# A change to a kernel

A Trainium2 kernel in Tile for eight cores. Each change is traced through the code before it is run; then its result is given, and at the end why.

## The inputs

From the reference program:

~~~python
kernel_name = 'mk_seq_preln_d2_jaxref_r4_616591'
~~~

The reference program's inputs, by name, type and shape, before any split over the cores:

~~~text
L0_attn_x: bfloat16 [4, 512, 1024]
L0_ffn_W_base: bfloat16 [1024, 1024]
L0_ffn_b_base: bfloat16 [1024]
L0_ffn_W_gate: bfloat16 [8, 1024]
L0_ffn_A: bfloat16 [8, 16, 1024]
L0_ffn_B: bfloat16 [8, 1024, 16]
L1_attn_wq_a: bfloat16 [256, 1024]
L1_attn_q_a_ln_w: bfloat16 [256]
L1_attn_wq_b: bfloat16 [4096, 256]
L1_attn_wkv_a: bfloat16 [128, 1024]
L1_attn_kv_a_ln_w: bfloat16 [64]
L1_attn_wkv_b: bfloat16 [6144, 64]
L1_attn_wo: bfloat16 [1024, 4096]
L1_ffn_W: bfloat16 [1024, 1024]
L1_ffn_b: bfloat16 [1024]
L1_ffn_A: bfloat16 [8, 16, 1024]
L1_ffn_B: bfloat16 [8, 1024, 16]
L1_ffn_router_W: bfloat16 [8, 1024]
L1_ffn_router_b: bfloat16 [8]
~~~

## The kernel

This version passes the check below.

~~~python
import contextlib
import math
import ml_dtypes
import numpy as np
import concourse.bass as bass
from concourse import mybir
from concourse.libnrt import PhysicalAddress
from concourse.replica_groups import get_dma_mask_from_physical, logical_to_physical_core_id
BF = mybir.dt.bfloat16
FH = mybir.dt.float16
F32 = mybir.dt.float32
I32 = mybir.dt.int32
ACT = mybir.ActivationFunctionType
ALU = mybir.AluOpType
AX = mybir.AxisListType
C4 = 11
GROUP = [list(range(8))]
SM_SCALE = 128 ** -0.5 * (0.1 * math.log(128.0) + 1.0) ** 2
W8 = ("core_a", "core_b", "hbm")
def input_shard_spec():
    return {
        "L0_ffn_W_base": (W8, None),
        "L0_ffn_W_gate": (None, W8),
        "L0_ffn_A": (None, None, W8),
        "L0_ffn_B": (None, W8, None),
        "L1_attn_wq_a": (None, W8),
        "L1_attn_wkv_a": (None, W8),
        "L1_attn_wq_b": (W8, None),
        "L1_attn_wkv_b": (W8, None),
        "L1_attn_wo": (None, W8),
        "L1_ffn_W": (W8, None),
        "L1_ffn_A": (None, None, W8),
        "L1_ffn_B": (None, W8, None),
        "L1_ffn_router_W": (None, W8),
    }
def _rope_tables():
    dim, base, factor = 64, 10000.0, 128.0
    def corr(r):
        return dim * math.log(2048 / (r * 2 * math.pi)) / (2 * math.log(base))
    low = max(math.floor(corr(32.0)), 0)
    high = min(math.ceil(corr(1.0)), dim - 1)
    hi = high + 0.001 if low == high else float(high)
    ramp = np.clip((np.arange(dim // 2, dtype=np.float32) - low) / (hi - low), 0.0, 1.0)
    keep = 1.0 - ramp
    extra = 1.0 / base ** (np.arange(0, dim, 2, dtype=np.float32) / dim)
    inv = extra / factor * (1.0 - keep) + extra * keep
    fr = np.outer(np.arange(512, dtype=np.float32), inv)
    emb = np.concatenate([fr, fr], -1)
    return np.cos(emb).astype(np.float32), np.sin(emb).astype(np.float32)
def _tables():
    p = np.arange(128)
    pairs = [(n, m) for n in range(4) for m in range(n, 4)]
    selg = np.zeros((128, 10, 64), np.float32)
    for k, (n, m) in enumerate(pairs):
        for lh in range(2):
            for c in {n * 4 + m, m * 4 + n}:
                selg[lh * 64:(lh + 1) * 64, k, lh * 32 + c] = 1.0
    perm = np.zeros((64, 64), np.float32)
    for j in range(32):
        perm[2 * j, j] = 1.0
        perm[2 * j + 1, j + 32] = 1.0
    rot = np.concatenate([-perm[:, 32:], perm[:, :32]], 1)
    pm = np.zeros((128, 192), np.float32)
    pm[:64, :64] = np.eye(64)
    pm[64:, 64:128] = perm
    pm[64:, 128:] = rot
    cb = np.concatenate([np.eye(128), pm, selg.reshape(128, 640)], 1).astype(ml_dtypes.bfloat16)
    m64 = np.zeros((128, 4, 16), np.float32)
    par = np.zeros((128, 128), np.float32)
    for i in range(128):
        h, q = i // 16, i % 16
        m64[i, h // 2, q] = 1.0
        par[i, (h % 2) * 64:(h % 2) * 64 + 64] = 1.0
    selr = np.zeros((128, 16), np.float32)
    selr[p, p % 16] = 1.0
    ch = np.concatenate([np.eye(128), m64.reshape(128, 64), par, selr], 1).astype(np.float16)
    pair = np.zeros((128, 128), np.float32)
    pair[p, p % 64] = 0.5
    pair[p, p % 64 + 64] = 0.5
    i2 = np.zeros((128, 2), np.float32)
    i2[:2] = np.eye(2)
    cf = np.concatenate([pair, i2], 1).astype(np.float32)
    cos, sin = _rope_tables()
    pf = np.zeros((8, 128, 386), np.float32)
    mk = np.zeros((8, 128, 128), np.float32)
    q = p % 16
    for r in range(8):
        pos = np.tile(8 * np.arange(64) + r, 2)
        pf[r, :64, 0:128] = 1.0
        pf[r, 64:, 0:128] = cos[pos].T
        pf[r, :64, 128:256] = sin[pos].T
        pf[r, 64:, 128:256] = sin[pos].T
        pf[r, :, 256:320] = cos[pos]
        pf[r, :, 320:384] = sin[pos]
        inr = ((pos >= 179) & (pos < 511)).astype(np.float32)
        for n2 in range(2):
            pf[r, n2 * 64:(n2 + 1) * 64, 384 + n2] = inr[:64]
        for rk in range(8):
            for ck in range(16):
                bad = (ck > q) | ((ck == q) & (rk > r))
                mk[r, :, rk * 16 + ck] = np.where(bad, 1e30, 0.0)
    return cb, ch, cf, pf, mk.astype(ml_dtypes.bfloat16)
def kernel(tc, ins, outs):
    nc = tc.nc
    out = outs[0]
    pid = nc.partition_id()
    cb_np, ch_np, cf_np, pf_np, mk_np = _tables()
    cb_d, ch_d, cf_d = nc.inline_tensor(cb_np, "tab_cb"), nc.inline_tensor(ch_np, "tab_ch"), nc.inline_tensor(cf_np, "tab_cf")
    pf_d, mk_d = nc.inline_tensor(pf_np, "tab_pf"), nc.inline_tensor(mk_np, "tab_mk")
    V, S, G, T = nc.vector, nc.scalar, nc.gpsimd, nc.tensor
    def bc(ap, shape):
        return ap.to_broadcast(shape)
    with tc.sbuf_pool(name="keep", bufs=1) as kp, tc.psum_pool(name="ps", bufs=2) as ps, \
            tc.sbuf_pool(name="wk", bufs=2) as wk:
        def ps_s():
            return ps.tile([128, 512], F32, name="s", tag="s", bufs=3)
        def ps_a(shape, dt):
            return ps.tile(shape, dt, name="a", tag="a")
        def ps_o(shape, dt=F32):
            return ps.tile(shape, dt, name="o", tag="o", bufs=1)
        def ps_f(shape, dt=F32):
            return ps.tile(shape, dt, name="f", tag="f", bufs=2)
        def c4(dt, cols, name):
            return wk.tile([128, cols], dt, name=name, tag="c4", bufs=C4)
        gr = kp.tile([128, 1024], FH, name="gr")
        w0 = kp.tile([128, 8, 1288], BF, name="w0")
        qa = kp.tile([128, 8, 448], BF, name="qa")
        wq = kp.tile([128, 8, 2, 768], FH, name="wq")
        wov = kp.tile([128, 8, 2, 1024], FH, name="wov")
        w1 = kp.tile([128, 8, 1288], BF, name="w1")
        kall = kp.tile([128, 2, 8, 128], FH, name="kall")
        rall = kp.tile([2, 2, 8, 8], F32, name="rall")
        e16 = kp.tile([128, 8192], BF, name="e16")
        won = e16[:, 0:4096].rearrange("p (b v) -> p b v", b=8)
        woT = e16[:, 4096:8192].rearrange("p (h d) -> p h d", h=4)
        yall = [e16[:].rearrange("p (r d) -> p r d", r=8),
                wq[:].rearrange("p r a f -> p (r a f)")[:, 0:8192].bitcast(BF).rearrange("p (r d) -> p r d", r=8)]
        kp2 = [gr[:].rearrange("p (a k) -> p a k", a=8), w0[:].rearrange("p r f -> p (r f)")[:, 4096:5120].bitcast(FH).rearrange("p (a k) -> p a k", a=8)]
        oT = w0[:].rearrange("p r f -> p (r f)")[:, 0:4096].bitcast(FH).rearrange("p (t h k) -> p t h k", t=2, h=16)
        cb = kp.tile([128, 960], BF, name="cb")
        ch = kp.tile([128, 336], FH, name="ch")
        cf = kp.tile([128, 130], F32, name="cf")
        pf = kp.tile([128, 386], F32, name="pf")
        mk = kp.tile([128, 128], BF, name="mk")
        x = kp.tile([128, 2, 1024], F32, name="x")
        idb, pmx, selg = cb[:, 0:128], cb[:, 128:320], cb[:, 320:960].rearrange("p (k c) -> p k c", k=10)
        idh, m64, par = ch[:, 0:128], ch[:, 128:192], ch[:, 192:320]
        selr, pairm, id2 = ch[:, 320:336], cf[:, 0:128], cf[0:2, 128:130]
        cosq, sinq, cosk, sink = pf[:, 0:128], pf[:, 128:256], pf[:, 256:320], pf[:, 320:384]
        def rsqrt(dst, src, eps, k):
            q_ = wk.tile([128, 4, 4], F32, name="rsq", bufs=6)
            v, y, a, z = (q_[:, j, 0:k] for j in range(4))
            V.tensor_scalar(v, src, eps, 256.0, op0=ALU.add, op1=ALU.mult)
            V.tensor_scalar(y.bitcast(I32), v.bitcast(I32), -0.5, 1597463007.0, op0=ALU.mult, op1=ALU.add)
            for src_, dst_, cst in ((y, z, 3.0), (z, dst, 12.0)):
                if k == 1:
                    V.scalar_tensor_tensor(a, v, src_, src_, op0=ALU.mult, op1=ALU.mult)
                else:
                    V.tensor_tensor(a, v, src_, op=ALU.mult)
                    V.tensor_tensor(a, a, src_, op=ALU.mult)
                V.scalar_tensor_tensor(dst_, a, cst, src_, op0=ALU.subtract, op1=ALU.mult)
        with tc.collective(replica_groups=GROUP, sems=14,
                           shared_outs=[t[:] for t in (gr, w0, qa, wq, wov, w1, kall, rall, e16)]) as cc:
            sems = list(cc.sems)
            def bcast(k, dst, src, pat):
                inc = cc.remote_dma_broadcast_einops(dst, src, remote_sem=sems[k], repeat=pat)
                cc.wait_inc(sems[k], inc, acquire=[dst])
            xA = c4(BF, 2048, "xA")[:].rearrange("p (n l) -> p n l", n=4)
            xB = c4(BF, 2048, "xB")[:].rearrange("p (t l) -> p t l", t=2)
            xv = ins["L0_attn_x"].rearrange("b (c r) l -> r c b l", r=8)[bass.ds(pid, 1)].rearrange("o c b l -> (o c) b l")
            for lh in range(2):
                (nc.sync, nc.scalar)[lh].dma_start(out=xA[lh * 64:(lh + 1) * 64], in_=xv[:, :, lh * 512:(lh + 1) * 512])
            warm = kp.tile([1, 1], F32, name="warm")
            G.memset(warm[:], 0.0)
            S.activation(warm[:], warm[:], ACT.Exp)
            nc.sync.dma_start(out=cf[:], in_=cf_d[:, :])
            nc.sync.dma_start(out=cb[:], in_=cb_d[:, :])
            nc.sync.dma_start(out=ch[:], in_=ch_d[:, :])
            n0 = c4(BF, 1664, "n0")
            n1 = c4(BF, 1536, "n1")
            n2_ = c4(BF, 2048, "n2")
            W0n, A0n, B0n, qan, kan = n0[:, 0:1024], n0[:, 1024:1152], n0[:, 1152:1280], n0[:, 1280:1536], n0[:, 1536:1664]
            W1n, A1n, B1n, gn = n1[:, 0:1024], n1[:, 1024:1152], n1[:, 1152:1280], n1[0:8, 1280:1536]
            qbn, qrhs, wvn = n2_[:, 0:1024], n2_[:, 1024:1792], n2_[:, 1792:2048]
            qan, gn = qan.rearrange("p (b d) -> p b d", b=2), gn.rearrange("p (b d) -> p b d", b=2)
            qbn, qrhs, wvn = qbn.rearrange("p (h d) -> p h d", h=4), qrhs.rearrange("p (h d) -> p h d", h=4), wvn.rearrange("p (h d) -> p h d", h=4)
            nc.sync.dma_start(out=W0n, in_=ins["L0_ffn_W_base"][:, :])
            nc.sync.dma_start(out=A0n, in_=ins["L0_ffn_A"].rearrange("e r d -> (e r) d"))
            nc.sync.dma_start(out=gn[:, 0], in_=ins["L0_ffn_W_gate"][:, :])
            nc.sync.dma_start(out=gn[:, 1], in_=ins["L1_ffn_router_W"][:, :])
            xvt = xv.rearrange("c (t n) l -> c n t l", n=2)
            for k in range(2):
                nc.sync.dma_start(out=xB[k * 64:(k + 1) * 64], in_=xvt[:, k])
            G.memset(qrhs, 0.0)
            wkvb = ins["L1_attn_wkv_b"].rearrange("(h p) d -> p h d", p=192)
            nc.sync.dma_start(out=qrhs[0:64, :, 0:64], in_=wkvb[0:64])
            nc.sync.dma_start(out=wvn, in_=wkvb[64:192])
            qw16 = kp.tile([128, 2], BF, name="qw16")
            nc.sync.dma_start(out=qw16[:], in_=ins["L1_attn_q_a_ln_w"].rearrange("(b p) -> p b", p=128))
            nc.sync.dma_start(out=won, in_=ins["L1_attn_wo"].rearrange("(b p) v -> p b v", p=128))
            bia = kp.tile([1, 2, 1024], BF, name="bia")
            nc.sync.dma_start(out=bia[:, 0], in_=ins["L0_ffn_b_base"][:].unsqueeze(0))
            nc.sync.dma_start(out=bia[:, 1], in_=ins["L1_ffn_b"][:].unsqueeze(0))
            nc.sync.dma_start(out=pf[:], in_=pf_d[bass.ds(pid, 1)].rearrange("o p f -> (o p) f"))
            nc.sync.dma_start(out=mk[:], in_=mk_d[bass.ds(pid, 1)].rearrange("o p f -> (o p) f"))
            kw16 = kp.tile([128, 64], BF, name="kw16")
            nc.sync.dma_start(out=kw16[:], in_=ins["L1_attn_kv_a_ln_w"][:].unsqueeze(0).to_broadcast([128, 64]))
            rb16 = kp.tile([2, 8], BF, name="rb16")
            nc.sync.dma_start(out=rb16[:], in_=ins["L1_ffn_router_b"][:].unsqueeze(0).to_broadcast([2, 8]))
            nc.sync.dma_start(out=W1n, in_=ins["L1_ffn_W"][:, :])
            nc.sync.dma_start(out=A1n, in_=ins["L1_ffn_A"].rearrange("e r d -> (e r) d"))
            nc.sync.dma_start(out=B1n.rearrange("p (e r) -> p e r", e=8), in_=ins["L1_ffn_B"].rearrange("e o r -> o e r"))
            rb8 = kp.tile([2, 8], F32, name="rb8")
            G.tensor_scalar(rb8[:], rb16[:], 0.125, None, op0=ALU.mult)
            win = kp.tile([128, 2], FH, name="win")
            G.tensor_copy(win[:], pf[:, 384:386])
            for h in range(4):
                G.tensor_copy(qrhs[64:128, h, 64:192], pmx[64:128, 64:192])
            ones = kp.tile([1, 128], BF, name="ones")
            G.memset(ones[:], 1.0)
            lhz = kall[:].rearrange("p t r k -> p (t r k)")[:, 0:512]
            V.memset(lhz, 0.0)
            def keep_warm(n, src):
                pz = ps_s()
                for _ in range(n):
                    T.matmul(pz[:], src[:, 0:128], src, start=True, stop=True, skip_group_check=True)
            keep_warm(12, lhz)
            ET = mybir.EngineType
            whole = contextlib.ExitStack()
            whole.enter_context(tc.manual_schedule(engines={ET.Pool}))
            early = contextlib.ExitStack()
            early.enter_context(tc.manual_schedule(engines={ET.PE}))
            st = wk.tile([128, 4, 6], F32, name="st", bufs=1)
            mv = wk.tile([128, 4, 2], F32, name="mv", bufs=1)
            me = wk.tile([128, 4, 2], F32, name="me", bufs=1)
            jk = wk.tile([128, 512], FH, name="jk", tag="pp", bufs=4)
            for n in (2, 3):
                S.activation(jk[:], xA[:, n], ACT.Identity, scale=1.0 / 512, accum_out=me[:, n, 0:1])
                S.activation(jk[:], xA[:, n], ACT.Square, scale=512.0 ** -0.5, accum_out=me[:, n, 1:2])
            nc.scalar.dma_start(out=B0n.rearrange("p (e r) -> p e r", e=8), in_=ins["L0_ffn_B"].rearrange("e o r -> o e r"))
            nc.scalar.dma_start(out=qan, in_=ins["L1_attn_wq_a"].rearrange("(b p) d -> p b d", p=128))
            nc.scalar.dma_start(out=kan, in_=ins["L1_attn_wkv_a"][:, :])
            nc.scalar.dma_start(out=qbn, in_=ins["L1_attn_wq_b"].rearrange("(h p) d -> p h d", p=128))
            for n in range(2):
                V.bn_stats(st[:, n], xA[:, n])
                V.bn_aggr(mv[:, n], st[:, n])
            V.tensor_copy(me[:, 0:2, 0], mv[:, 0:2, 0])
            V.tensor_tensor(me[:, 0:2, 1], mv[:, 0:2, 0], mv[:, 0:2, 0], op=ALU.mult)
            V.tensor_tensor(me[:, 0:2, 1], me[:, 0:2, 1], mv[:, 0:2, 1], op=ALU.add)
            pst = ps_o([128, 8])
            T.matmul(pst[:], pairm, me[:].rearrange("p n k -> p (n k)"), start=True, stop=True)
            keep_warm(7, cb[:, 320:832])
            mr = wk.tile([128, 4, 2], F32, name="mr", bufs=1)
            V.tensor_copy(mr[:], pst[:].rearrange("p (n k) -> p n k", k=2))
            m2 = wk.tile([128, 4], F32, name="m2", bufs=1)
            V.tensor_tensor(m2[:], mr[:, :, 0], mr[:, :, 0], op=ALU.mult)
            V.tensor_tensor(m2[:], mr[:, :, 1], m2[:], op=ALU.subtract)
            rsqrt(mr[:, :, 1], m2[:], 1e-5, 4)
            V.scalar_tensor_tensor(m2[:], mr[:, :, 0], -1.0, mr[:, :, 1], op0=ALU.mult, op1=ALU.mult)
            hA = c4(FH, 2048, "hA")[:].rearrange("p (n l) -> p n l", n=4)
            psg = ps_o([64, 512])
            prods = []
            for n in range(3, -1, -1):
                w = 4 - n
                if n < 2:
                    S.activation(hA[:, n], xA[:, n], ACT.Identity, scale=mr[:, n, 1:2], bias=m2[:, n:n + 1])
                else:
                    V.tensor_scalar(hA[:, n], xA[:, n], mr[:, n, 0:1], mr[:, n, 1:2], op0=ALU.subtract, op1=ALU.mult)
                prod = c4(FH, 2048, "prod")[:].rearrange("p (j l) -> p j l", j=4)
                for j0 in range(0, w, 2):
                    j1 = min(j0 + 2, w) if n == 0 else w
                    if j0 < 2 or n == 0:
                        (G if n == 3 else V).tensor_tensor(prod[:, j0:j1], bc(hA[:, n:n + 1], [128, j1 - j0, 512]), hA[:, n + j0:n + j1], op=ALU.mult)
                base = sum(4 - j for j in range(n))
                prods.append([(selg[:, base + j], prod[:, j]) for j in range(w)])
            early.close()
            early.enter_context(tc.manual_schedule(engines={ET.PE, ET.DVE, ET.Activation}))
            mms = prods[1] + prods[2] + prods[0] + prods[3]
            for k, (sel_, prod_) in enumerate(mms):
                T.matmul(psg[:], sel_, prod_, start=(k == 0), stop=(k == 9))
            gs = wk.tile([128, 1024], FH, name="gs", tag="pp", bufs=4)
            for lh in range(2):
                S.activation(gs[0:16, lh * 512:(lh + 1) * 512], psg[lh * 32:lh * 32 + 16], ACT.Copy, scale=512.0 ** -0.5)
            bcast(0, gr[:], gs[0:16, :], "R p f -> S (R p) f")
            hT = c4(FH, 2048, "hT")[:].rearrange("p (a j n c) -> p a j n c", a=2, j=4, n=4)
            for j in range(4):
                pt = ps_a([128, 4, 2, 64], FH)
                for n in range(4):
                    T.transpose(pt[:, n].rearrange("p a c -> p (a c)"), hA[:, n, j * 128:(j + 1) * 128], idh)
                S.copy(hT[:, :, j].rearrange("p a n c -> p n a c"), pt[:])
            s1 = c4(BF, 1288, "s1")
            pt = ps_a([128, 1024], BF)
            for b in range(8):
                T.transpose(pt[:, b * 128:(b + 1) * 128], W0n[:, b * 128:(b + 1) * 128], idb)
            S.copy(s1[:, 0:1024], pt[:])
            pt = ps_a([128, 1024], BF)
            T.transpose(pt[:, 0:128], B0n, idb)
            T.transpose(pt[:, 128:256], A0n, idb)
            T.transpose(pt[:, 256:264], gn[:, 0], idb[0:8, 0:8])
            T.transpose(pt[:, 264:272], gn[:, 1], idb[0:8, 0:8])
            V.tensor_copy(s1[:, 1024:1288], pt[:, 0:264])
            bcast(1, w0[:], s1[:, 0:1288], "R p f -> S p R f")
            s5 = c4(BF, 1288, "s5")
            V.tensor_copy(s5[:, 1280:1288], pt[:, 264:272])
            s2 = c4(BF, 448, "s2")
            pt = ps_a([128, 1024], BF)
            for b in range(2):
                T.transpose(pt[:, b * 128:(b + 1) * 128], qan[:, b], idb)
            S.copy(s2[:, 0:256], pt[:, 0:256])
            pk = ps_a([128, 192], F32)
            T.matmul(pk[:], kan, pmx, start=True, stop=True)
            V.tensor_copy(s2[:, 256:448], pk[:])
            bcast(2, qa[:], s2[:], "R p f -> S p R f")
            qw = kp.tile([128, 2], F32, name="qw")
            V.tensor_scalar(qw[:], qw16[:], -SM_SCALE, None, op0=ALU.mult)
            def prep_wq():
                s3 = c4(FH, 1536, "s3")[:].rearrange("p (a f) -> p a f", a=2)
                for lb in range(2):
                    pq, pr_ = ps_s(), ps_a([128, 256], F32)
                    for h in range(4):
                        lw = qbn[:, h, lb * 128:(lb + 1) * 128]
                        T.matmul(pq[:, h * 128:(h + 1) * 128], lw, qrhs[:, h, 0:128], start=True, stop=True)
                        T.matmul(pr_[:, h * 64:64 + h * 64], lw, qrhs[:, h, 128:192], start=True, stop=True)
                    S.activation(s3[:, lb, 0:512], pq[:], ACT.Copy, scale=qw[:, lb:lb + 1])
                    S.activation(s3[:, lb, 512:768], pr_[:], ACT.Copy, scale=qw[:, lb:lb + 1])
                bcast(3, wq[:], s3, "R p a f -> S p R a f")
            s4_, WT = [], {}
            def prep_wov_t(h, copy=True):
                pt = WT[h] = (ps_f if h < 2 else ps_a)([128, 1024], BF)
                for b in range(8):
                    T.transpose(pt[:, b * 128:(b + 1) * 128], won[:, b, h * 128:(h + 1) * 128], idb)
                if copy:
                    prep_wov_c(h)
            def prep_wov_c(h):
                S.copy(woT[:, h], WT[h][:])
            def prep_wov_m(pr, *halves):
                if pr == 0:
                    s4_.append(c4(FH, 2048, "s4")[:].rearrange("p (a f) -> p a f", a=2))
                for half in halves:
                    po = ps_f([128, 512])
                    for hh in range(2):
                        T.matmul(po[hh * 64:(hh + 1) * 64, :], wvn[:, pr * 2 + hh],
                                 woT[:, pr * 2 + hh, half * 512:(half + 1) * 512], start=True, stop=True)
                    S.copy(s4_[0][:, pr, half * 512:(half + 1) * 512], po[:])
            def prep_w1():
                pt = ps_a([128, 1024], BF)
                for b in range(8):
                    T.transpose(pt[:, b * 128:(b + 1) * 128], W1n[:, b * 128:(b + 1) * 128], idb)
                S.copy(s5[:, 0:1024], pt[:])
                pt = ps_a([128, 1024], BF)
                T.transpose(pt[:, 0:128], B1n, idb)
                T.transpose(pt[:, 128:256], A1n, idb)
                V.tensor_copy(s5[:, 1024:1280], pt[:, 0:256])
            pg = ps_o([128, 8, 16])
            for b in range(8):
                T.matmul(pg[:, b], gr[:, b * 128:(b + 1) * 128], selr, start=True, stop=True)
            gv = pg[:].rearrange("p b (m n) -> p b n m", m=4)
            mx = wk.tile([128, 8, 4], F32, name="mx", bufs=1)
            V.tensor_reduce(mx[:], gv, axis=AX.X, op=ALU.max)
            e = wk.tile([128, 2, 8, 16], F32, name="e", bufs=1)
            em = lambda k: e[:, k].rearrange("p b (m n) -> p b m n", m=4)
            en = lambda k: e[:, k].rearrange("p b (m n) -> p b n m", m=4)
            V.tensor_tensor(em(0), pg[:].rearrange("p b (m n) -> p b m n", m=4), bc(mx[:].unsqueeze(2), [128, 8, 4, 4]), op=ALU.subtract)
            S.activation(e[:, 0], e[:, 0], ACT.Exp)
            prep_wq()
            se = wk.tile([128, 8, 4], F32, name="se", bufs=1)
            V.tensor_reduce(se[:], en(0), axis=AX.X, op=ALU.add)
            V.reciprocal(se[:], se[:])
            V.tensor_tensor(em(1), em(0), bc(se[:].unsqueeze(2), [128, 8, 4, 4]), op=ALU.mult)
            V.tensor_scalar(e[:, 1, :, 0:16:5], e[:, 1, :, 0:16:5], 1.0, None, op0=ALU.add)
            P2 = wk.tile([128, 8, 16, 2], FH, name="P2", bufs=1)
            for d in range(2):
                V.tensor_copy(P2[:, :, :, d], e[:, 1])
            prep_wov_t(0)
            prep_wov_t(1)
            hTv = hT.rearrange("p a j n c -> p (a j) n c")
            st0 = [wk.tile([128, 2, 6], F32, name="lnst", bufs=4) for _ in range(2)]
            PM = []
            for b in range(8):
                if b % 4 == 0:
                    PM.append([ps_s() if b == 0 else ps_f([128, 512]) for t in range(2)])
                    for t in range(2):
                        T.matmul(PM[-1][t][:], idb, xB[:, t, b * 128:b * 128 + 512], start=True, stop=False, skip_group_check=True)
                bb, pm_ = b % 4, PM[b // 4]
                tmp = wk.tile([128, 1024], FH, name="tmp", tag="pp", bufs=4)
                (G if b == 3 else V).tensor_tensor(tmp[:].rearrange("p (m n c d) -> p (m n) c d", m=4, n=4, d=2).rearrange("p (m n) c d -> p m n (c d)", m=4).rearrange("p m n (c d) -> p m n c d", d=2),
                                bc(P2[:, b].rearrange("p (m n) d -> p m n d", m=4).unsqueeze(3), [128, 4, 4, 32, 2]),
                                bc(hTv[:, b].unsqueeze(2), [128, 4, 4, 64]).rearrange("p m n (c d) -> p m n c d", d=2), op=ALU.mult)
                tv = tmp[:].rearrange("p (m t k) -> p m t k", m=4, t=2)
                for t in range(2):
                    for m in range(4):
                        T.matmul(pm_[t][:, bb * 128:(bb + 1) * 128], tv[:, m, t], idh, start=False, stop=(m == 3), skip_group_check=True)
            def msg_out(t, b2):
                V.bn_stats(st0[t][:, b2], PM[b2][t][:])
                S.copy(x[:, t, b2 * 512:(b2 + 1) * 512], PM[b2][t][:])
            prep_wov_t(2, False)
            prep_wov_t(3, False)
            keep_warm(7, cb[:, 320:832])
            msg_out(0, 0)
            prep_wov_c(2)
            msg_out(0, 1)
            prep_wov_c(3)
            def norm_stats(ts, s_):
                k_ = len(ts)
                mv_ = wk.tile([128, 4, 2], F32, name="lnmv", bufs=4)
                for j, t in enumerate(ts):
                    V.bn_aggr(mv_[:, j * 2:j * 2 + 2, 0], s_[t][:])
                rsqrt(mv_[:, 0:k_, 1], mv_[:, 1:k_ * 2:2, 0], 1e-5, k_)
                V.scalar_tensor_tensor(mv_[:, 2:2 + k_, 1], mv_[:, 0:k_ * 2:2, 0], -1.0, mv_[:, 0:k_, 1], op0=ALU.mult, op1=ALU.mult)
                return [(mv_[:, j * 2:j * 2 + 1, 0], mv_[:, j:j + 1, 1], mv_[:, 2 + j:3 + j, 1]) for j in range(k_)]
            def norm_apply(t, sc):
                lt = c4(FH, 2048, "lnh")
                S.activation(lt[:, 640:1024], x[:, t, 640:1024], ACT.Identity, scale=sc[1], bias=sc[2])
                V.tensor_scalar(lt[:, 0:640], x[:, t, 0:640], sc[0], sc[1], op0=ALU.subtract, op1=ALU.mult)
                return lt
            def transpose_h(h_, hT_):
                p0, p1 = ps_a([128, 5, 128], FH), ps_a([128, 3, 128], FH)
                for b_ in range(8):
                    T.transpose(p0[:, b_] if b_ < 5 else p1[:, b_ - 5], h_[:, b_ * 128:(b_ + 1) * 128], idh)
                V.tensor_copy(hT_[:, 0:5], p0[:])
                S.copy(hT_[:, 5:8], p1[:])
            def layer_norm_b(lt):
                h_, hT_ = lt[:, 0:1024], lt[:, 1024:2048].rearrange("p (b k) -> p b k", b=8)
                transpose_h(h_, hT_)
                return hT_
            st_ = {}
            def ffn0_gate(t, h1):
                pl = ps_o([128, 136])
                for b in range(8):
                    T.matmul(pl[:], h1[:, b], w0[:, b, 1152:1288], start=(b == 0), stop=(b == 7))
                st_[t] = [pl]
            def ffn0_route(t):
                pl, = st_[t]
                lg = wk.tile([128, 4, 8], F32, name="lg", bufs=4)
                lg0, m8, ge, rw = (lg[:, j] for j in range(4))
                V.tensor_copy(lg0, pl[:, 128:136])
                V.max(m8, lg0)
                V.tensor_scalar(ge, lg0, m8[:, 1:2], None, op0=ALU.is_ge)
                V.tensor_scalar(lg0, lg0, m8[:, 0:1], None, op0=ALU.subtract)
                S.activation(lg0, lg0, ACT.Exp)
                V.tensor_tensor(rw, lg0, ge, op=ALU.mult)
                sm = wk.tile([128, 1], F32, name="sm", bufs=4)
                V.tensor_reduce(sm[:], rw, axis=AX.X, op=ALU.add)
                V.reciprocal(sm[:], sm[:])
                V.tensor_scalar(rw, rw, sm[:], None, op0=ALU.mult)
                tw = wk.tile([128, 2, 128], FH, name="tw")
                V.tensor_tensor(tw[:, 0].rearrange("p (e r) -> p e r", e=8), pl[:, 0:128].rearrange("p (e r) -> p e r", e=8),
                                bc(rw.unsqueeze(2), [128, 8, 16]), op=ALU.mult)
                st_[t] = [tw]
            F0 = {}
            def ffn0_base(t, half, b0, b1, h1):
                if b0 == 0:
                    F0[t, half] = ps_s()
                    T.matmul(F0[t, half][:], ones[:], bia[:, 0, half * 512:(half + 1) * 512], start=True, stop=False)
                for b in range(b0, b1):
                    T.matmul(F0[t, half][:], h1[:, b], w0[:, half * 4:half * 4 + 4, b * 128:(b + 1) * 128], start=False, stop=False)
            def ffn0_mix(t):
                tw, = st_[t]
                pt = ps_a([128, 128], FH)
                T.transpose(pt[:], tw[:, 0], idh)
                S.copy(tw[:, 1], pt[:])
            def ffn0_lora(t, half):
                T.matmul(F0[t, half][:], st_[t][0][:, 1], w0[:, half * 4:half * 4 + 4, 1024:1152], start=False, stop=True)
            def ffn0_out(t, half):
                hs = slice(half * 512, (half + 1) * 512)
                V.tensor_tensor(x[:, t, hs], F0[t, half][:], x[:, t, hs], op=ALU.add)
                V.bn_stats(st1[t][:, half], x[:, t, hs])
            def lat_mm(h2):
                pl = ps_f([128, 448])
                for b in range(8):
                    T.matmul(pl[:], h2[:, b], qa[:, b], start=(b == 0), stop=(b == 7))
                return pl
            def lat_a(t, pl):
                k1 = wk.tile([128, 2, 64], F32, name="k1", bufs=1)
                V.tensor_tensor(k1[:, 0], pl[:, 320:384], cosk, op=ALU.mult)
                V.tensor_tensor(k1[:, 1], pl[:, 384:448], sink, op=ALU.mult)
                ss = wk.tile([128, 4], F32, name="ss")
                sj = wk.tile([128, 256], FH, name="sj", bufs=1)
                S.activation(sj[:, 0:64], pl[:, 256:320], ACT.Square, scale=1.0 / 8, accum_out=ss[:, 0:1])
                S.activation(sj[:], pl[:, 0:256], ACT.Square, scale=1.0 / 16, accum_out=ss[:, 1:2])
                nat = wk.tile([128, 384], FH, name="nat", bufs=1)
                V.tensor_tensor(nat[:, 64:128], k1[:, 0], k1[:, 1], op=ALU.add)
                rsqrt(ss[:, 2:4], ss[:, 0:2], 1e-6, 2)
                V.scalar_tensor_tensor(nat[:, 0:64], pl[:, 256:320], ss[:, 2:3], kw16[:], op0=ALU.mult, op1=ALU.mult)
                S.activation(nat[:, 128:384], pl[:, 0:256], ACT.Copy, scale=ss[:, 3:4])
                st_[2 + t] = nat
            LK = {}
            def send_keys(t):
                bcast(6 + t, kall[:, t], LK[t][:, 0], "R p f -> S p R f")
            def lat_b(t):
                nat = st_[2 + t]
                lat = wk.tile([128, 3, 128], FH, name="lat")
                pk_, pt = ps_o([128, 128], FH), ps_a([128, 2, 128], FH)
                T.transpose(pk_[:], nat[:, 0:128], idh)
                V.tensor_copy(lat[:, 0], pk_[:])
                LK[t] = lat
                if t == 0:
                    send_keys(0)
                for j in range(2):
                    T.transpose(pt[:, j], nat[:, (j + 1) * 128:(j + 2) * 128], idh)
                S.copy(lat[:, 1:3], pt[:])
                return lat[:, 1:3]
            def queries(t, hg, ql):
                qt = c4(FH, 2048, "qt")
                q = qt[:, 0:1024].rearrange("p (a h q) -> p h a q", a=8, h=8)
                t2 = qt[:, 1024:1536]
                v = lambda ap, n: ap.rearrange("p (h a q) -> p h a q", h=n, a=8)
                b4 = lambda ap, n: bc(ap.rearrange("p (a q) -> p a q", a=8).unsqueeze(1), [128, n, 8, 16])
                hold = {}
                def main_pe(rr):
                    pq = hold[rr] = ps_f([128, 512])
                    for h in range(4):
                        for lb in range(2):
                            T.matmul(pq[:, h * 128:(h + 1) * 128], wq[:, hg * 2 + rr, lb, h * 128:(h + 1) * 128], ql[:, lb], start=(lb == 0), stop=(lb == 1))
                def main_v(rr):
                    V.tensor_tensor(q[:, rr * 4:rr * 4 + 4], v(hold[rr][:], 4), b4(cosq, 4), op=ALU.mult)
                def rot_pe():
                    pq = hold[2] = ps_f([128, 512])
                    for k in range(4):
                        for lb in range(2):
                            T.matmul(pq[:, k * 128:(k + 1) * 128], wq[:, hg * 2 + k // 2, lb, 512 + k % 2 * 128:640 + k % 2 * 128], ql[:, lb], start=(lb == 0), stop=(lb == 1))
                def rot_v():
                    V.tensor_tensor(v(t2, 4), v(hold[2][:], 4), b4(sinq, 4), op=ALU.mult)
                def add(rr):
                    for k in range(2):
                        dst = q[64:128, rr * 4 + k:rr * 4 + 4:2]
                        (G if k else V).tensor_tensor(dst, dst, v(t2[k * 64:(k + 1) * 64, rr * 256:(rr + 1) * 256], 2), op=ALU.add)
                chunks = [[lambda: rot_pe()],
                          [lambda: main_pe(0), lambda: rot_v()],
                          [lambda: main_pe(1), lambda: main_v(0), lambda: add(0)],
                          [lambda: main_v(1), lambda: add(1)]]
                return qt[:, 0:1024].rearrange("p (a k) -> p a k", a=8), chunks
            def values_zero():
                ve = c4(FH, 1536, "veo")[:].rearrange("p (a f) -> p a f", a=8)
                G.memset(ve[:, :, 0:64], 0.0)
                G.memset(ve[:, :, 128:192], 0.0)
                return ve
            def keys(t):
                V.tensor_copy(kp2[t].rearrange("p a (r c) -> p a r c", r=8), kall[:, t].rearrange("p r (a c) -> p a r c", a=8))
            def values(t, ve):
                pv_ = ps_a([128, 8, 64], FH)
                for a in range(8):
                    T.transpose(pv_[:, a], kp2[t][0:64, a], idh[0:64, 0:64])
                V.tensor_copy(ve[:, :, 64:128], pv_[:])
                return ve
            class Unit:
                pass
            blocks = [(t, hg) for t in range(2) for hg in range(4)]
            units = []
            for t, hg in blocks:
                for i in range(4):
                    for n in range(2):
                        u = Unit()
                        u.t, u.hg, u.i, u.n, u.w, u.k = t, hg, i, n, 128 * (i + 1), len(units)
                        units.append(u)
            def st_S(u):
                u.s = ps_s()
                T.matmul(u.s[:, 0:u.w], Q[u.t, u.hg][:, u.n * 4 + u.i], kp2[u.t][:, u.n * 4:u.n * 4 + u.i + 1].rearrange("p a k -> p (a k)"),
                         start=True, stop=False, skip_group_check=True)
                T.matmul(u.s[:, u.w - 128:u.w], idb, mk[:], start=False, stop=True, skip_group_check=True)
            def st_M(u):
                u.mn = wk.tile([128, 1], F32, name="mn", bufs=4)
                V.tensor_reduce(u.mn[:], u.s[:, 0:u.w], axis=AX.X, op=ALU.min)
            def st_E(u):
                if u.i == 0 and u.n == 0:
                    RS[u.t, u.hg] = wk.tile([128, 2, 4], F32, name="rs", bufs=3)
                u.pp = wk.tile([128, 2, 512], FH, name="pp", tag="pp", bufs=4)
                S.activation(u.pp[:, 0, 0:u.w], u.s[:, 0:u.w], ACT.Exp, scale=-1.0, bias=u.mn[:], accum_out=RS[u.t, u.hg][:, u.n, u.i:u.i + 1])
            def st_X(u):
                u.pt = ps_a([128, 4, 128], FH)
                for j in range(u.i + 1):
                    T.transpose(u.pt[:, j], u.pp[:, 0, j * 128:(j + 1) * 128], idh)
            def st_C(u):
                (V.tensor_copy if u.k % 4 == 3 else S.copy)(u.pp[:, 1, 0:u.w], u.pt[:, 0:u.i + 1].rearrange("p j k -> p (j k)"))
            def st_O(u):
                if u.i == 0 and u.n == 0:
                    PO[u.t, u.hg] = ps_o([128, 2, 4, 4, 16])
                po = PO[u.t, u.hg]
                pe = u.pp[:, 1].rearrange("p (j h e q) -> p j e h q", j=4, e=2, q=16)
                for j in range(u.i + 1):
                    T.matmul(po[:, u.n, u.i], VE[u.t][:, u.n * 4 + j, 64:192], pe[:, j, 0], start=(j == 0), stop=False, skip_group_check=True)
                    T.matmul(po[:, u.n, u.i], VE[u.t][:, u.n * 4 + j, 0:128], pe[:, j, 1], start=False, stop=(j == u.i), skip_group_check=True)
            def finish(t, hg, last=False):
                rs, hold = RS[t, hg], {}
                def a():
                    nb = hold["nb"] = c4(FH, 2048, "nb")
                    V.reciprocal(rs[:], rs[:])
                    G.tensor_tensor(nb[:, 0:512].rearrange("p (a k) -> p a k", a=8), bc(m64.unsqueeze(1), [128, 8, 64]),
                                    bc(rs[:].rearrange("p n i -> p (n i)").unsqueeze(2), [128, 8, 64]), op=ALU.mult)
                    S.copy(nb[:, 1024:2048].bitcast(F32), PO[t, hg][:].rearrange("p n i h q -> p (n i h q)"))
                def b():
                    pn = hold["pn"] = ps_a([128, 512], F32)
                    T.matmul(pn[:], par, hold["nb"][:, 0:512], start=True, stop=True)
                def c():
                    V.tensor_tensor(oT[:, t, hg * 4:hg * 4 + 4].rearrange("p h (a q) -> p a h q", a=8),
                                    hold["nb"][:, 1024:2048].bitcast(F32).rearrange("p (a h q) -> p a h q", a=8, h=4),
                                    hold["pn"][:].rearrange("p (a h q) -> p a h q", a=8, h=4), op=ALU.mult)
                def a_last():
                    nb = hold["nb"] = c4(FH, 2048, "nb")
                    V.reciprocal(rs[:], rs[:])
                    V.tensor_tensor(nb[:, 0:512].rearrange("p (a k) -> p a k", a=8), bc(m64.unsqueeze(1), [128, 8, 64]),
                                    bc(rs[:].rearrange("p n i -> p (n i)").unsqueeze(2), [128, 8, 64]), op=ALU.mult)
                def b_last():
                    b()
                    S.copy(hold["nb"][:, 1024:2048].bitcast(F32), hold["pn"][:])
                def c_last():
                    V.tensor_tensor(oT[:, t, hg * 4:hg * 4 + 4].rearrange("p h (a q) -> p a h q", a=8),
                                    PO[t, hg][:].rearrange("p n i h q -> p (n i) h q"),
                                    hold["nb"][:, 1024:2048].bitcast(F32).rearrange("p (a h q) -> p a h q", a=8, h=4), op=ALU.mult)
                return (a_last, b_last, c_last) if last else (a, b, c)
            PW = {}
            def project(t, p0, p1):
                for half in range(2):
                    hs = slice(half * 512, (half + 1) * 512)
                    if p0 == 0:
                        PW[t, half] = ps_f([128, 512])
                    pw = PW[t, half]
                    for g in range(p0, p1, 4):
                        for pr in range(g, g + 4):
                            T.matmul(pw[:], oT[:, t, pr], wov[:, pr // 2, pr % 2, hs], start=(pr == 0), stop=(pr == 15))
                        yield
                    if p1 == 16:
                        if half == 0:
                            PW[t, "st"] = wk.tile([128, 2, 6], F32, name="lnst", bufs=4)
                        V.tensor_tensor(x[:, t, hs], pw[:], x[:, t, hs], op=ALU.add)
                        V.bn_stats(PW[t, "st"][:, half], x[:, t, hs])
                        yield
            F = {}
            def ffn1_norm(t):
                lt = norm_apply(t, norm_stats((0,), [PW[t, "st"]])[0])
                h_, h3 = lt[:, 0:1024], lt[:, 1024:2048].rearrange("p (b k) -> p b k", b=8)
                F[t] = {"h": h_, "h3": h3}
            def ffn1_router(t, between=lambda: None):
                h_ = F[t]["h"]
                pq = ps_a([128, 8, 2], F32)
                for b in range(8):
                    T.matmul(pq[:, b], h_[:, b * 128:(b + 1) * 128], win[:], start=True, stop=True)
                qm = wk.tile([128, 8, 2], BF, name="qm", bufs=2)
                qm2 = wk.tile([128, 8, 2], BF, name="qm2", bufs=2)
                V.tensor_copy(qm[:], pq[:])
                V.tensor_tensor(qm2[:], pq[:], qm[:], op=ALU.subtract)
                between()
                keep_warm(1, cb[:, 320:832])
                pr_ = ps_a([2, 8], F32)
                for k_, q_ in enumerate((qm, qm2)):
                    for b in range(8):
                        T.matmul(pr_[:], q_[:, b], w1[:, b, 1280:1288], start=(k_ == 0 and b == 0), stop=(k_ == 1 and b == 7))
                rsd = wk.tile([2, 8], F32, name="rsd")
                V.scalar_tensor_tensor(rsd[:], pr_[:], -1.0 / 332, rb8[:], op0=ALU.mult, op1=ALU.subtract)
                F[t]["rsd"] = rsd
            def ffn1_send(t):
                bcast(8 + t, rall[:, t], F[t]["rsd"][:], "R p f -> S p R f")
            def ffn1_transpose(t):
                h_, h3 = F[t]["h"], F[t]["h3"]
                transpose_h(h_, h3)
            def ffn1_lowrank(t):
                ptt = ps_a([128, 128], F32)
                for b in range(8):
                    T.matmul(ptt[:], w1[:, b, 1152:1280], F[t]["h3"][:, b], start=(b == 0), stop=(b == 7))
                tS = F[t]["tS"] = wk.tile([128, 128], F32, name="tS", bufs=2)
                S.copy(tS[:], ptt[:])
            def ffn1_base(t, half, tile_=None, b0=0, b1=8):
                if b0 == 0:
                    F[t][half] = tile_
                    T.matmul(tile_[:], ones[:], bia[:, 1, half * 512:(half + 1) * 512], start=True, stop=False)
                o_ = F[t][half]
                for b in range(b0, b1):
                    T.matmul(o_[:], F[t]["h3"][:, b], w1[:, half * 4:half * 4 + 4, b * 128:(b + 1) * 128], start=False, stop=False)
            def ffn1_route(t):
                rl = wk.tile([2, 12], F32, name="rl")
                V.tensor_reduce(rl[:, 0:8], rall[:, t].rearrange("p r e -> p e r"), axis=AX.X, op=ALU.add)
                V.tensor_reduce(rl[:, 8:9], rl[:, 0:8], axis=AX.X, op=ALU.min)
                S.activation(rl[:, 0:8], rl[:, 0:8], ACT.Exp, scale=-1.0, bias=rl[:, 8:9], accum_out=rl[:, 9:10])
                V.reciprocal(rl[:, 9:10], rl[:, 9:10])
                rx = wk.tile([2, 8, 16], F32, name="rx")
                V.tensor_scalar(rx[:], bc(rl[:, 0:8].unsqueeze(2), [2, 8, 16]), rl[:, 9:10], 2.0, op0=ALU.mult, op1=ALU.mult)
                prw = ps_a([128, 2], F32)
                T.matmul(prw[:], rx[:].rearrange("p e r -> p (e r)"), id2, start=True, stop=True)
                tT = F[t]["tT"] = wk.tile([128, 2, 64], FH, name="tT")
                V.tensor_tensor(tT[:], F[t]["tS"][:].rearrange("p (n c) -> p n c", n=2), bc(prw[:].unsqueeze(2), [128, 2, 64]), op=ALU.mult)
            def ffn1_lora(t, half):
                T.matmul(F[t][half][:], F[t]["tT"][:].rearrange("p n c -> p (n c)"), w1[:, half * 4:half * 4 + 4, 1024:1152], start=False, stop=True)
            def ffn1_out(t, half):
                F[t]["y"] = yall[t][:, 0]
                hs = slice(half * 512, (half + 1) * 512)
                if t == 0 and half == 0:
                    yc = c4(F32, 512, "yc")[:]
                    S.copy(yc, F[t][half][:])
                    G.tensor_tensor(F[t]["y"][:, hs], yc, x[:, t, hs], op=ALU.add)
                    return
                V.tensor_tensor(F[t]["y"][:, hs], F[t][half][:], x[:, t, hs], op=ALU.add)
            ov = out.rearrange("(t n) (c r) d -> t n c r d", n=2, r=8)
            def send(k, t, y, hs):
                for arm in tc.SwitchCoreId([mybir.EngineType.Pool], n=128):
                    rank = arm.logical % 8
                    phys = [logical_to_physical_core_id(arm.logical - rank + r, arm.node_id_4) for r in range(8)]
                    masks = [get_dma_mask_from_physical(p_, phys[0]) for p_ in phys]
                    dst = PhysicalAddress.from_phys(phys[0], node_id=arm.node_id_4)
                    if rank == 0:
                        cc.wait_inc(sems[k], sum(m.bit_count() for m in masks[1:]), acquire=[yall[t][:, 1:8, hs]])
                    else:
                        cc.remote_dma(yall[t][:, rank, hs], y[:, hs], remote_sem=sems[k], pid=dst.pnc, routing_id=dst.rid, dma_engine_mask=masks[rank])
            def store(t, half):
                hs = slice(half * 512, (half + 1) * 512)
                send(10 + t * 2 + half, t, F[t]["y"], hs)
                with tc.If(pid == 0):
                    for n in range(2):
                        nc.sync.dma_start(out=ov[t, n, :, :, hs], in_=yall[t][n * 64:(n + 1) * 64, :, hs])
            early.close()
            st1 = [wk.tile([128, 2, 6], F32, name="lnst", bufs=4) for _ in range(2)]
            Q, VE, PO, RS = {}, {}, {}, {}
            ql = []
            with tc.manual_schedule(engines={ET.PE, ET.DVE, ET.Activation}):
                ha = norm_apply(0, norm_stats((0,), st0)[0])
                msg_out(1, 0)
                h1 = [layer_norm_b(ha)]
                keep_warm(1, cb[:, 320:832])
                msg_out(1, 1)
                ffn0_gate(0, h1[0])
                ffn0_route(0)
                ffn0_base(0, 0, 0, 8, h1[0])
                ffn0_mix(0)
                hb = norm_apply(1, norm_stats((1,), st0)[0])
                ffn0_base(0, 1, 0, 2, h1[0])
                ffn0_lora(0, 0)
                ffn0_out(0, 0)
                ffn0_base(0, 1, 2, 8, h1[0])
                ffn0_lora(0, 1)
                h1.append(layer_norm_b(hb))
                ffn0_out(0, 1)
                ffn0_gate(1, h1[1])
                prep_wov_m(0, 0, 1)
                prep_wov_m(1, 0)
                ha = norm_apply(0, norm_stats((0,), st1)[0])
                prep_wov_m(1, 1)
                ffn0_base(1, 0, 0, 8, h1[1])
                h2 = layer_norm_b(ha)
                pl0 = lat_mm(h2)
                ffn0_route(1)
                ffn0_base(1, 1, 0, 8, h1[1])
                lat_a(0, pl0)
                ffn0_mix(1)
                ve0 = values_zero()
                ql.append(lat_b(0))
                bcast(4, wov[:], s4_[0], "R p a f -> S p R a f")
                ffn0_lora(1, 0)
                ffn0_lora(1, 1)
                Q[0, 0], ch_ = queries(0, 0, ql[0])
                ch_[0][0]()
                ffn0_out(1, 0)
                for c_ in ch_[1:]:
                    for f in c_:
                        f()
                keys(0)
            with contextlib.nullcontext():
                work = {k: [] for k in range(-2, 80)}
                for b, (t, hg) in enumerate(blocks[1:]):
                    nxt, ch_ = None, None
                    def start(t=t, hg=hg, b=b):
                        Q[t, hg], ch2 = queries(t, hg, ql[t])
                        for j, c_ in enumerate(ch2):
                            work[b * 8 + 2 + j] += c_
                    work[b * 8 + 1].append(start)
                def second():
                    lt = norm_apply(1, norm_stats((1,), st1)[0])
                    yield
                    hT_ = layer_norm_b(lt)
                    yield
                    lat_a(1, lat_mm(hT_))
                    yield
                    yield
                    ql.append(lat_b(1))
                    for _ in range(3):
                        yield
                    send_keys(1)
                gen2 = second()
                for k in range(1, 18, 2):
                    work[k].append(lambda: next(gen2, None))
                work[-2].append(lambda: VE.__setitem__(0, values(0, ve0)))
                work[-1].append(lambda: ffn0_out(1, 1))
                work[4].append(prep_w1)
                work[12].append(lambda: bcast(5, w1[:], s5[:, 0:1288], "R p f -> S p R f"))
                work[23].append(lambda: (keys(1), VE.__setitem__(1, values(1, values_zero()))))
                def chain():
                    yield from project(0, 0, 16)
                    ffn1_norm(0)
                    yield
                    yield
                    ffn1_router(0)
                    yield
                    ffn1_transpose(0)
                    yield
                    ffn1_lowrank(0)
                    yield
                    yield
                    ffn1_send(0)
                    for _ in range(6):
                        yield
                    ffn1_route(0)
                    yield
                    while True:
                        if step[0] < 57:
                            yield
                        else:
                            break
                    yield from project(1, 0, 12)
                step = [0]
                gen = chain()
                for k in range(34, 64):
                    work[k].append(lambda: next(gen, None))
                hand = contextlib.ExitStack()
                hand.enter_context(tc.manual_schedule(engines={ET.PE, ET.DVE, ET.Activation}))
                for k in range(-2, 64):
                    if k == 2:
                        hand.close()
                        hand2 = contextlib.ExitStack()
                        hand2.enter_context(tc.manual_schedule(engines={ET.Activation}))
                    if k == 63:
                        hand2.close()
                    step[0] = k
                    if 0 <= k + 2 < 64:
                        st_S(units[k + 2])
                        st_M(units[k + 2])
                    if 0 <= k + 1 < 64:
                        st_E(units[k + 1])
                    if 0 <= k < 64:
                        st_X(units[k])
                        st_C(units[k])
                    if 0 <= k - 1 < 64:
                        st_O(units[k - 1])
                        if (k - 1) % 8 == 7:
                            a, b, c = finish(*blocks[(k - 1) // 8])
                            a()
                            work[k + 1].append(b)
                            work[k + 2].append(c)
                    for f in work.get(k, []):
                        f()
                step[0] = 64
                for _ in gen:
                    pass
                a, b, c = finish(*blocks[7], last=True)
                a()
                b()
                st_O(units[63])
            with tc.manual_schedule(engines={ET.PE, ET.DVE, ET.Activation}):
                ffn1_base(0, 0, ps_s(), 0, 3)
                c()
                for _ in project(1, 12, 16):
                    pass
                ffn1_base(0, 0, None, 3, 8)
                ffn1_lora(0, 0)
                ffn1_out(0, 0)
                store(0, 0)
                ffn1_base(0, 1, ps_s())
                ffn1_lora(0, 1)
                ffn1_norm(1)
                ffn1_router(1, lambda: ffn1_transpose(1))
                ffn1_send(1)
                ffn1_out(0, 1)
                store(0, 1)
                ffn1_base(1, 0, ps_f([128, 512]), 0, 2)
                ffn1_lowrank(1)
                ffn1_base(1, 0, None, 2, 6)
                ffn1_route(1)
                ffn1_base(1, 0, None, 6, 8)
                ffn1_base(1, 1, ps_f([128, 512]), 0, 1)
                ffn1_lora(1, 0)
                ffn1_out(1, 0)
                store(1, 0)
                ffn1_base(1, 1, None, 1, 8)
                ffn1_lora(1, 1)
                ffn1_out(1, 1)
                store(1, 1)
            whole.close()
~~~

## The check

Each version is built for the chip and then run in the instruction-level simulator with its race detector on. The run must end, and the outputs must be finite and agree with the reference within bounds. A version can fail by a data race, a semaphore race, a deadlock, NaN or inf, wrong values, a read of memory that it has not written, or a refusal by the build. The simulator fills memory that was never written with NaN and refuses most reads of bytes that still belong to an earlier tile. Tile gives a tile its slot at its first write; tiles of one tag take their slots in the order in which the code first writes them, while other ready work may be reordered; a deadlock over slots is found when the kernel is built.

## Change 1, to the kernel above

~~~diff
--- before.py
+++ after.py
@@ -814,7 +814,7 @@
                     if k == 2:
                         hand.close()
                         hand2 = contextlib.ExitStack()
-                        hand2.enter_context(tc.manual_schedule(engines={ET.Activation}))
+                        hand2.enter_context(tc.manual_schedule(engines={ET.PE, ET.DVE}))
                     if k == 63:
                         hand2.close()
                     step[0] = k
~~~

### Trace

1. One hunk, in the `for k in range(-2, 64)` loop at `if k == 2:`. `hand2` now holds `{ET.PE, ET.DVE}` in written order instead of `{ET.Activation}`, until `hand2.close()` at k = 63. No buffer, shape, semaphore or index changes. What changes is which streams are reorderable for k = 2..62: TensorE and VectorE become fixed, ScalarE becomes free. Pool stays fixed through `whole`. The pools touched are those with tight slots: PSUM `s` (3), `a` (2), `f` (2), `o` (1), and the `wk` tags.

2. Data dependencies first. Does freeing ScalarE lose an order? `st_E` reads `u.s` and `u.mn`, and `st_C` reads `u.pt`. These are tile accesses whose dependencies are tracked, so semaphores follow whichever order is chosen. Freeing ScalarE creates no unordered access.

3. Fixing TensorE and VectorE: a written-order stream can stall if a tile's first write needs a slot whose present holder is released only by a later instruction of that same stream. Each PSUM tag needs this test.

4. Tag `s`, 3 slots: step k writes unit k+2, then `st_E(units[k + 1])` reads unit k+1. At k = 2, units 3 and 4 are live and unit 2 was read by `st_E` at k = 1. Three slots suffice.

5. Tag `f`, 2 slots: block 1's queries start at k = 1. `rot_pe` is at k = 2, `main_pe(0)` then `rot_v` at k = 3, and `main_pe(1)` then `main_v(0)` at k = 4. At k = 5, `work[5]` holds the `gen2` call first, so `lat_mm` takes the slot that `main_v(0)` released; `main_v(1)` follows. Each first write finds a slot whose last read is earlier in the code.

6. Tag `o`, 1 slot. Its users in the loop are `PO[u.t, u.hg] = ps_o([128, 2, 4, 4, 16])`, first written when `u.i == 0 and u.n == 0`, and `pk_` in `lat_b`. Units 8b..8b+7 form block b. `st_O(units[k-1])` runs at step k, so PO of block b, for b = 0 to 6, is first written at k = 8b+1 and last written at k = 8b+8, where `finish(...)`'s `a()` reads it with `S.copy(..., PO[t, hg]...)`. Block 0 is held over k = 1..8 and block 1 over k = 9..16.

7. When does `lat_b(1)` run? `gen2` is advanced at k = 1, 3, 5, ..., 17. The calls are: k = 1 `norm_apply`, k = 3 `layer_norm_b`, k = 5 `lat_a(1, lat_mm(hT_))`, k = 7 the bare second `yield`, k = 9 `ql.append(lat_b(1))`. Within step 9, `st_O(units[k - 1])` comes before `for f in work.get(k, [])`.

8. Written order at k = 9 on TensorE is therefore: `st_S(units[11])`, `st_X(units[9])`, then `st_O(units[8])`, which first writes PO[0,1] and takes the only `o` slot. Next, in `work[9]`, `start` only builds lambdas, and then `lat_b(1)` issues `T.transpose(pk_[:], nat[:, 0:128], idh)`, the first write of the next `o` tile.

9. Can that transpose get its slot? PO[0,1] is released only after `st_O(units[9])`..`st_O(units[15])`, which are TensorE matmuls at k = 10..16, and the `S.copy` at k = 16. All those matmuls stand behind the transpose on the fixed TensorE stream. The transpose waits for the release, and the release waits for matmuls behind it: a cycle.

10. Does freeing ScalarE break it? The `S.copy` of PO needs units 9..15 already accumulated, so no. Could `pk_` go before PO[0,1]? Tiles of one tag are first written in code order, and the TensorE stream has the same order, so no.

11. Why did the earlier version escape? TensorE and VectorE were free there, so the `pk_` transpose and its `V.tensor_copy(lat[:, 0], pk_[:])` could slide past step 16. The fixed ScalarE copy of `pt` at k = 9 uses tag `a` and does not need `pk_`. Pool's `send_keys(1)` is written at k = 15, and the PO release does not depend on it.

12. Remaining places, briefly: `finish` puts `pn` in tag `a` with `b` at k+1 and `c` at k+2. That matters only after k = 9, which is not reached.

13. Forecast: the single `o` slot closes a cycle at k = 9 on every schedule that honours the written TensorE order. Slot cycles are found when the kernel is built, ahead of any numeric check, so a deadlock is expected.

Verdict before the run: it deadlocks (chance of passing: 4 in 100).

### Result

The version deadlocked.

~~~text
concourse.bass_interp.DeadlockException: Deadlock detected!
Tile o_1099 (needed by I-1101, InstMatmult from kernel.py::494) is waiting for a slot of tag 'o' (without tag= or offset=, a tile's tag is its name) of pool 'ps' (bufs=1); all of that tag's slots are held by o_1094.
If the tiles on a line above must be live at the same time, raise bufs= for their tag or give some of them another tag.
Core 0, ins I-1102, InstTensorCopy from kernel.py::495 deadlocked waiting for instruction I-1101, InstMatmult from kernel.py::494 to complete in instruction I-1102
Core 0, ins I-1103, InstMatmult from kernel.py::500 deadlocked waiting for instruction I-1101, InstMatmult from kernel.py::494 to start in instruction I-1103
Core 0, ins I-1104, InstMatmult from kernel.py::500 deadlocked waiting for instruction I-1103, InstMatmult from kernel.py::500 to start in instruction I-1104
Core 0, ins I-1105, InstTensorCopy from kernel.py::501 deadlocked waiting for instruction I-1104, InstMatmult from kernel.py::500 to complete in instruction I-1105
Core 0, ins I-1105, InstTensorCopy from kernel.py::501 deadlocked waiting for instruction I-1103, InstMatmult from kernel.py::500 to complete in instruction I-1105
Core 0, ins I-1107, InstMatmult from kernel.py::593 deadlocked waiting for instruction I-1103, InstMatmult from kernel.py::500 to start in instruction I-1107
Core 0, ins I-1107, InstMatmult from kernel.py::593 deadlocked waiting for instruction I-1104, InstMatmult from kernel.py::500 to start in instruction I-1107
Core 0, ins I-1109, InstMatmult from kernel.py::558 deadlocked waiting for instruction I-1107, InstMatmult from kernel.py::593 to start in instruction I-1109
Core 0, ins I-1110, InstMatmult from kernel.py::560 deadlocked waiting for instruction I-1109, InstMatmult from kernel.py::558 to start in instruction I-1110
Core 0, ins I-1112, InstTensorReduce from kernel.py::563 deadlocked waiting for instruction I-1109, InstMatmul
~~~

## Trying a fix

Steps 7 to 9 found this fault: o_1099, wanted by I-1101 at line 494, is `pk_` of `lat_b(1)`, and o_1094 is `PO[0,1]`. The repair must give `pk_` a slot outside tag `o` while TensorE and VectorE keep the written order.

~~~diff
--- before.py
+++ after.py
@@ -491,5 +491,5 @@
                 nat = st_[2 + t]
                 lat = wk.tile([128, 3, 128], FH, name="lat")
-                pk_, pt = ps_o([128, 128], FH), ps_a([128, 2, 128], FH)
+                pk_, pt = ps_a([128, 128], FH), ps_a([128, 2, 128], FH)
                 T.transpose(pk_[:], nat[:, 0:128], idh)
                 V.tensor_copy(lat[:, 0], pk_[:])
~~~

At k = 9 tag `a` serves units 8 and 9, then `pk_`, `pt` and `pn`. Each first write finds one of two slots whose last reader stands earlier in the code; `pn` is read by `c` at k = 10 before unit 11. The `f` tiles of `project` and `queries` at k = 34 to 37 also fit two slots, because each release is by an earlier matmul's reader on VectorE. No space is added. A tight cycle elsewhere is the remaining risk. Chance of passing: 85 in 100.

The patched version passed the check.

The run confirms that tag `a` can carry `pk_`; the patched version was not run on a chip. The patch cures the fault and keeps the fixed streams. It also moves `pk_` of `lat_b(0)`, which was not at fault, and adds waits on tag `a`. Tag `f`, idle at k = 9, would likely serve, untested. In the forecast, "At k = 9 tag `a` serves units 8 and 9" is false: unit 8 is served at k = 8. "The repair must give `pk_` a slot outside tag `o`" is too strict: calling `lat_b(1)` in `work[8]`, after `a()` has read `PO[0,0]` and before `PO[0,1]` is first written, would likely end the cycle within tag `o`, untested.

## Why change 1 failed

A fixed stream cannot step past a first write that waits for a slot, so at least one holder of that tag's slots must have nothing that its release needs standing behind that write on the same stream, or waiting for something that does. The rule follows from the message and from Tile's slot rule. Before the change TensorE and VectorE were free from k = 2, so the `pk_` transpose and its copy could move later, past the release of `PO[0,1]`.

On a chip. The build stops while the instructions are being ordered, so no program exists and nothing reaches a chip.

The trace in hindsight. The forecast was right, by the true cause: steps 7 to 9 decided it. Step 12 is false: "That matters only after k = 9, which is not reached." `finish(*blocks[0])` runs at k = 8 and does `work[k + 1].append(b)`, so the first `pn` matmul is written in step 9 itself, after `lat_b(1)`; the message shows it likely as I-1107, waiting behind I-1103 and I-1104. With `pk_` in tag `a`, that `pn` is one more user of the same two slots in the patched version, and the pass shows that they suffice. The failing run settles that a free ScalarE does not break the cycle; the slide in step 11 is a likely account that no printed run shows. No second fault appeared.

To carry over. When a change fixes an engine's written order, list for each tag the first writes on that engine that may find every slot taken. For each, check that for at least one holder no write or read which its release needs stands behind that first write on the same fixed stream, or waits for something that does. A last read on another engine may be written later: at k = 35 `main_pe(0)` finds both `f` slots held, by `PW[0, 0]` and the rotated product, and `rot_v`, written after it, frees one on VectorE without waiting for it.
